# A change to a kernel

A Trainium2 kernel in raw Bass. Each change is traced through the code before it is run; then its result is given, and at the end why.

## The inputs

From the reference program:

~~~python
kernel_name = 'mk_flamingo_gated_d4_seqx_r4_8a89f1'
~~~

The reference program's inputs, by name, type and shape:

~~~text
x: float32 [8, 256, 256]
ctx_768: float32 [8, 256, 192]
mask_BxS_bk0: bool [8, 256]
g_xattn: float32 [4]
g_ffn: float32 [4]
L0_xattn_Wv: float32 [128, 256]
L0_xattn_bv: float32 [128]
L0_xattn_Wt: float32 [128, 192]
L0_xattn_bt: float32 [128]
L0_ffn_router_w: float32 [8, 256]
L0_ffn_router_b: float32 [8]
L0_ffn_w1: float32 [8, 256, 1024]
L0_ffn_b1: float32 [8, 1024]
L0_ffn_w2: float32 [8, 1024, 256]
L0_ffn_b2: float32 [8, 256]
L0_ffn_gamma: float32 [256]
L0_ffn_beta: float32 [256]
L1_xattn_Wq: float32 [256, 256]
L1_xattn_Wkv: float32 [512, 192]
L1_ffn_Wg: float32 [8, 256]
L1_ffn_W1: float32 [8, 682, 256]
L1_ffn_W2: float32 [8, 682, 256]
L1_ffn_W3: float32 [8, 256, 682]
L2_xattn_w_q: float32 [256, 1024]
L2_xattn_w_k: float32 [192, 1024]
L2_xattn_w_v: float32 [192, 1024]
L2_xattn_w_o: float32 [1024, 256]
L2_xattn_b_o: float32 [256]
L2_ffn_gate_w: float32 [8, 256]
L2_ffn_gate_bias: float32 [8]
L2_ffn_w1: float32 [8, 256, 256]
L2_ffn_w3: float32 [8, 256, 256]
L2_ffn_w2: float32 [8, 256, 256]
L2_ffn_sw1: float32 [512, 256]
L2_ffn_sw3: float32 [512, 256]
L2_ffn_sw2: float32 [256, 512]
L3_xattn_Wq: float32 [256, 256]
L3_xattn_bq: float32 [256]
L3_xattn_Wk: float32 [192, 256]
L3_xattn_bk: float32 [256]
L3_xattn_Wv: float32 [192, 256]
L3_xattn_bv: float32 [256]
L3_xattn_Wo: float32 [256, 256]
L3_xattn_bo: float32 [256]
L3_ffn_g_info: float32 [12, 2, 256]
L3_ffn_W_qkv: float32 [256, 768]
L3_ffn_W_proj: float32 [256, 256]
L3_ffn_b_proj: float32 [256]
~~~

## The kernel

This version passes the check below. Parts that the changes do not touch are left out, as marked.

~~~python
import math
from collections import defaultdict
from contextlib import ExitStack
import concourse.bass as bass
from concourse import mybir
F32 = mybir.dt.float32
U8 = mybir.dt.uint8
I32 = mybir.dt.int32
F32R = mybir.dt.float32r
ALU = mybir.AluOpType
ACT = mybir.ActivationFunctionType
AXX = mybir.AxisListType.X
RMAX = bass.bass_isa.ReduceOp.max
P = 128
B, S, D = 8, 256, 256
T = S // P
NT = B * T
DC = D // P
CTX, CK = 192, 96
NH = 16
# ... lines 21 to 23 left out
ROWS = 256
# ... lines 25 to 31 left out
NE = 8
# ... lines 33 to 38 left out
PAIRS = NH // 2
FIRST_ROOM = 5
def by_pool(h):
    return h
# ... lines 43 to 56 stand in the diff
        self.kdim = P if own else CK
        self.top = 50 if own else 48
        self.vs = 17
        self.loads = 160 if own else 96
        self.base = defaultdict(int)
        self.place, self.used = {}, [0] * ROOMS
# ... lines 63 to 82 left out
L2X = Attn("l2x", 64, 0.125)
# ... lines 84 to 87 left out
        self.name, self.f, self.ring, self.cuts, self.slots, self.shared = name, f, ring, cuts, slots, shared
# ... lines 89 to 91 left out
        self.first = NBLK if shared else 0
        self.jobs = [tuple(range(shared))] * self.first + [(shared + k,) for k in range(NE + DYN)]
        self.sets = shared + NE + DYN
# ... lines 95 to 131 left out
L1F = Mix("l1f", F1, 2, (1536, 2816), 14, 0)
L2F = Mix("l2f", F2, 5, (1024,), 14, 2)
# ... lines 134 to 149 left out
        self.k, self.per = 0, per
# ... lines 151 to 154 left out
    def link(self, ins):
        self.k += 1
        ins.then_inc(self.sem, 1)
        self.eng.wait_ge(self.sem, self.base + self.k)
def build(nc, a, out, layers=8):
    ctx = ExitStack()
    with ctx:
# ... lines 162 to 168 left out
        bank = [ctx.enter_context(nc.psum_tensor(f"bank{k}", [P, 512], F32)) for k in range(8)]
        x = sb("x", [P, NT, D])
        ident = sb("ident", [P, P])
# ... lines 172 to 174 left out
        tgx = sb("tgx", [P, 4])
# ... lines 176 to 186 left out
        wo = {s.name: sb(f"wo_{s.name}", [P, DC, D]) for s in (L3X, L3F)}
        bo = {s.name: sb(f"bo_{s.name}", [P, D]) for s in (L2X, L3X, L3F)}
# ... lines 189 to 193 left out
        EW = expert_size(F1)
# ... lines 195 to 229 left out
        ew = under("ew", [P, 2, EW])
# ... lines 231 to 257 left out
        xn = sb("xn", [P, T, D])
        xt = sb("xt", [P, DC, S])
        ct = sb("ct", [CK, 2, S])
# ... lines 261 to 265 left out
        q8 = cut(8 * S).rearrange("p (g s) -> p g s", g=8)
        qT = q8
        kT = cut(8 * S).rearrange("p (g s) -> p g s", g=8)
# ... lines 269 to 274 stand in the diff
        xtb = [xt, xt2]
        guided = 1200
        sq = [arena[:, guided + k * 512:guided + (k + 1) * 512] for k in range(2)]
# ... lines 278 to 300 left out
        tmp = scr[:, 0:D]
        z = scr[:, D:2 * D]
        nmax = sb("nmax", [P, NH + 1, T])
        esum = sb("esum", [P, NH, T])
        rec = sb("rec", [P, NH])
        recs = sb("recs", [P, T, NH])
        idle = sb("idle", [P, 3])
# ... lines 308 to 310 left out
        mhalf = sb("mhalf", [P, 2 * NH]); minus1 = sb("minus1", [P, 2 * T])
        strict = sb("strict", [P, P])
        second = sb("second", [P, NT, NE])
# ... lines 314 to 330 left out
        def xnb(b, t):
            return xn[:, t, :] if b == 0 else on[t][:, :]
        names = ("x_in", "w0_in", "w0f_in", "att_in", "consts", "tanh", "phase", "out_done", "w3_in", "w2a_in", "w2b_in",
                 "xn", "xnT", "xt", "rq", "rd", "zero")
# ... lines 335 to 342 stand in the diff
                   "w0", "w1", "w2", "w3", "w4", "wd0", "wd1", "wd2", "wd3", "wd4", "wh", "ws", "xg0", "xg1", "xg2", "xg3",
                   "ys0", "ys1", "ys2", "ys3", "tp", "xh", "xl", "a", "sil", "hid", "y", "yo", "dve")
        L2F.base.update(L1F.total)
        sm = group("sim", "q", "sq", "qc", "prod", "sums", "sqrt", "dve", "pool")
        pk = group("pk", *L1X.total, "dve", "mr", "mc", "qi", "bv", "bp")
# ... lines 348 to 353 left out
        n_phase = {"l0x": 1, "l0f": 2, "l1x": 3, "l1f": 4, "l2x": 5, "l2f": 6, "l3x": 7, "sim": 8, "l3f": 9}
        order = [["l0x"], ["l0f"], ["l1x"], ["l1f"], ["l2x"], ["l2f"], ["l3x"], ["sim", "l3f"]]
        run = [n for l in order[:layers] for n in l]
        attn = {s.name: s for s in (L2X,)}
        packs = {s.name: s for s in (L1X, L3X, L3F)}
        asked, requests = {}, 0
        for n, one in (("l0x", 1 + B), ("l0f", 1 + B), ("l1x", B), ("l1f", 1), ("l2x", B), ("l2f", 1), ("l3x", B),
                       ("sim", 2)):
            asked[n] = requests
            requests += one
        for n, m in (("l0x", l0x), ("l0f", l0f), ("sim", sm), ("l2x", ph["l2x"])):
            m["asked"] = asked[n]
        mixes = {s.name: s for s in (L1F, L2F)}
        def entries(name, n):
            return n + sum(B for k in n_phase if n_phase[k] < n_phase[name] and k not in packs)
        def entered(name, n):
            return n + (n_phase[name] - 1) * B
        @block.sync
        def _(sp):
            sp.dma_start(x[:, :, :], a["x"].rearrange("b (t p) d -> p (b t) d", p=P)).then_inc(g["x_in"], 16)
            for dst, src in ((w0v[:, :, :], a["w0v"]), (w0t[:, :, :], a["w0t"]), (b0v[:, :], a["b0v"]),
# ... lines 375 to 386 stand in the diff
            contexts("l0x", l0x["ct"], l0x["vt"], 1)
            def load_set(s, w, src, free_up=None, free_down=None):
                n = w - s.shared
                if n < 0:
                    src = src[NE + w, :, :]
                elif n < NE:
                    src = src[n, :, :]
                else:
                    sp.wait_ge(mo["dy"], s.base["dy"] + 1)
                    e = sp.value_load(dyni[0:1, 0, n - NE:n - NE + 1], min_val=0, max_val=NE - 1)
                    src = src[bass.ds(e, 1), :, :].rearrange("o p w -> (o p) w")
                if free_up:
                    sp.wait_ge(mo["a"], free_up)
                for part in range(s.parts):
                    sp.dma_start(weights(ew, s, w, part), src[:, s.columns(part)]).then_inc(mo[s.loaded(w, part)[0]], 16)
                if free_down:
# ... lines 403 to 409 stand in the diff
                m, r, at = mo, rooms[s.name], s.base
                def block(k):
                    e = k - s.first
                    if e < NE:
                        return slice(e * (XROWS // ROWS), e * (XROWS // ROWS) + 1)
                    return bass.ds(sp.value_load(dyni[0:1, 1, e - NE:e - NE + 1], min_val=0, max_val=BLOCKS - 1), 1)
                def rows_for(k):
                    e = k - s.first
                    if e == 0:
                        sp.wait_ge(m["sc"], at["sc"] + 16 * 2 * NT)
                    if e == NE:
                        sp.wait_ge(m["dy"], at["dy"] + 1)
                    if e >= 4:
                        sp.wait_ge(m["tp"], at["tp"] + k - 3)
# ... lines 424 to 441 left out
            def packing(s):
# ... lines 443 to 446 left out
                def maxima(n, c):
                    b, k = s.place[f"m{c}", n]
                    sp.wait_ge(m[f"mf{b}"], at[f"mf{b}"] + k + 1)
                    for j in range(2):
                        r0 = 64 * j + s.top
                        sp.dma_start(qpack[n % 3][r0:r0 + 2, 4 * c:4 * c + 4, :].bitcast(F32),
                                     nmT[c][8 * j:8 * j + 8, :]).then_inc(m[f"nl{c}"], 16)
                def rows_of(pack, hl, j, parts, done):
                    for slot, part in enumerate(parts):
                        r0 = 64 * j + 16 * slot
                        sp.dma_start(pack[r0:r0 + 16, :, :].bitcast(F32), hl[:, part, j, :].bitcast(F32)).then_inc(done, 16)
                def masks_of(n, pack, j, row, done):
                    for t in range(T):
                        r0 = 32 * (n % 2 * T + t) + row
# ... lines 461 to 466 left out
                for n in range(-3, B):
                    ahead = 0 <= n + 2 < B
# ... lines 469 to 479 left out
                    if ahead:
# ... lines 481 to 484 left out
                        sp.wait_ge(m["ks"], at["ks"] + 2 * n + 6)
# ... lines 486 to 494 left out
            if "l1x" in run:
                packing(L1X)
            if "l1f" in run:
# ... lines 498 to 505 stand in the diff
            if "l3f" in run:
                packing(L3F)
            sp.wait_ge(g["phase"], len(run))
            sp.dma_start(out.rearrange("b (t p) d -> p (b t) d", p=P), x[:, :, :]).then_inc(g["out_done"], 16)
            sp.wait_ge(g["out_done"], 16)
        @block.gpsimd
        def _(pool):
            nc.gpsimd.memset(ident[:, :], 0.0).then_inc(g["consts"], 1)
# ... lines 514 to 520 left out
            nc.gpsimd.memset(mhalf[:, :], -0.5).then_inc(g["consts"], 1)
            nc.gpsimd.memset(minus1[:, :], -1.0).then_inc(g["consts"], 1)
# ... lines 523 to 573 left out
            def root(m, k, out_, in_, power):
                pool.wait_ge(g["rq"], m["asked"] + k)
                nc.gpsimd.tensor_tensor(out_, in_, power, ALU.pow).then_inc(g["rd"], 1)
# ... lines 577 to 610 left out
                def filled(what, n):
                    b, k = s.place[what, n]
                    pool.wait_ge(m[f"mf{b}"], at[f"mf{b}"] + k + 1)
# ... lines 614 to 692 left out
                    for sem_, jobs, pairs in (("w2b_in", 22, later2[2:4]), ("w2a_in", 23, later2[0:2])):
# ... lines 694 to 699 left out
            def gather(s, n):
                m, at = mo, s.base
                if n >= 3:
                    pool.wait_ge(m["ga"], at["ga"] + n - 2)
                for t in range(T):
                    for w in range(2):
                        nc.gpsimd.indirect_dma_start(
                            rooms[s.name].back[n % 3][:, w, t, :], None, all_rows,
                            bass.IndirectOffsetOnAxis(ap=sli[:, w, n * T + t:n * T + t + 1], axis=0))\
                            .then_inc(m[f"gt{n % 3}"], 16)
            for name in run:
# ... lines 711 to 725 left out
                elif name == "sim":
                    root(sm, 1, rstda[:, :], rstda[:, :], mhalf[:, 0:NT])
                    root(sm, 2, ss[:, 0:NH], ss[:, 0:NH], mhalf[:, 0:NH])
                    pool.wait_ge(sm["dve"], SIM_STEPS_BEFORE)
# ... lines 730 to 755 stand in the diff
        @block.vector
        def _(dve):
            V = nc.vector
            stt, ts, tt = V.scalar_tensor_tensor, V.tensor_scalar, V.tensor_tensor
            def root(m, k, ins):
                ins.then_inc(g["rq"], 1)
                dve.wait_ge(g["rd"], m["asked"] + k)
# ... lines 763 to 772 left out
            def stats_of(n):
                for t in range(T):
                    ins = V.bn_stats(bsta[:, n * T + t, :], x[:, n * T + t, :])
                return ins
# ... lines 777 to 785 left out
            def normalise(n, b):
                for t in range(T):
                    r = bass.ds(n * T + t, 1)
                    ts(xnb(b, t), x[:, n * T + t, :], mva[:, r, 0], rstda[:, r],
                       ALU.subtract, ALU.mult).then_inc(g["xn"], 1)
            def add_to_x(n, t, branch, scalar):
                return stt(x[:, n * T + t, :], branch, scalar, x[:, n * T + t, :], ALU.mult, ALU.add)
            def similarity():
# ... lines 794 to 797 left out
                def finish(n, b):
                    dve.wait_ge(l0x["rows"], n + 1)
                    for t in range(T):
                        ch.link(ts(tmp, bank[5][:, 0:S], norms[:, t:t + 1], 1.0 / COS_EPS, ALU.mult, ALU.min))
                        ch.link(tt(tmp, bank[2 + b][:, t * S:(t + 1) * S], tmp, ALU.mult))
                        ch.link(add_to_x(n, t, tmp, tgx[:, 0:1]))
                    V.memset(idle[:, 1:2], 0.0).then_inc(l0x["fin"], 1)
# ... lines 805 to 820 left out
            def feed_forward():
# ... lines 822 to 824 left out
                def step(n, b, first, last):
# ... lines 826 to 833 left out
                    V.memset(idle[:, 1:2], 0.0).then_inc(l0f["yc"], 1)
# ... lines 835 to 841 left out
                V.memset(idle[:, 0:1], 0.0).then_inc(g["phase"], 1)
            def add_rows(ch, s, n):
                m, at = mo, s.base
                dve.wait_ge(m[f"gt{n % 3}"], at[f"gt{n % 3}"] + 16 * 2 * T * (n // 3 + 1))
                for w in range(2):
                    for t in range(T):
                        r = n * T + t
                        ins = stt(x[:, r, :], rooms[s.name].back[n % 3][:, w, t, :], gw[:, w, r:r + 1], x[:, r, :],
                                  ALU.mult, ALU.add)
                    ch.link(ins)
                V.memset(idle[:, 0:1], 0.0).then_inc(m["ga"], 1)
            def attention(s, gi):
# ... lines 854 to 859 stand in the diff
                    V.memset(idle[:, 0:1], 0.0)
                    for t in range(T):
# ... lines 862 to 924 stand in the diff
                ch = Chain(dve, m["dve"], at["dve"])
                gate = (tgf if s.own else tgx)[:, gi:gi + 1]
                def made(what, n):
                    b, k = s.place[what, n]
                    dve.wait_ge(m[f"mp{b}"], at[f"mp{b}"] + k + 1)
                    return bank[FIRST_ROOM + b], m[f"mf{b}"]
                def filled(what, n):
                    b, k = s.place[what, n]
                    dve.wait_ge(m[f"mf{b}"], at[f"mf{b}"] + k + 1)
                def statistics(n):
                    for t in range(T):
                        ins = V.bn_stats(bst[:, t, :], x[:, n * T + t, :])
                    ch.link(ins)
                    for t in range(T):
                        ins = V.bn_aggr(mv[:, t, :], bst[:, t, :])
                    ch.link(ins)
                    ts(rstd[:, :], mv[:, :, 1], LN_EPS, None, ALU.add).then_inc(g["rq"], 1)
                def normal(n):
                    if n > 0:
                        made("xT", n - 1)
                    if not s.own:
                        dve.wait_ge(g["rd"], asked[s.name] + n + 1)
                    for t in range(T):
                        r = n * T + t
                        mean, scale = (mva[:, r, 0:1], rstda[:, r:r + 1]) if s.own else (mv[:, t, 0:1], rstd[:, t:t + 1])
                        ts(xn[:, t, :], x[:, r, :], mean, scale, ALU.subtract, ALU.mult).then_inc(g["xn"], 1)
                def maximum(n, h):
                    c, j, r = h // 8, h % 2, h % 8 // 2
                    dve.wait_ge(m["s"], at["s"] + n * NH + h + 1)
                    V.tensor_reduce(nmf[:, c, :, j, r], bank[h % 2][:, :].rearrange("p (t k) -> p t k", t=T),
                                    AXX, ALU.max, negate=True).then_inc(m["mx"], 1)
# ... lines 956 to 1013 left out
                def finish(n):
                    src, done = made("y", n)
                    dve.wait_ge(m["xb"], at["xb"] + n + 1)
                    rows = x[:, n * T:(n + 1) * T, :]
                    stt(rows, src[:, :].rearrange("p (t d) -> p t d", t=T), gate, rows, ALU.mult, ALU.add).then_inc(done, 1)
# ... lines 1019 to 1202 left out
            def guide():
# ... lines 1204 to 1213 left out
                def step(n, b, first, last):
# ... lines 1215 to 1218 left out
                    heads = bass.ds(n * T * NH, T * NH)
# ... lines 1220 to 1224 left out
                    V.tensor_reduce(ssq[:, heads], by_head(sq[b]), AXX, ALU.add).then_inc(sm["qc"], 1)
# ... lines 1226 to 1279 left out
        def _(act):
            A = nc.scalar.activation
            def copy(dst, src):
                return A(dst, src, ACT.Copy)
            def turned(name, n, b=0, first_bank=6):
                act.wait_ge(g["xnT"], entries(name, n) + 1)
                copy(xtb[b][:, :, :], bank[first_bank + b][:, :].rearrange("p (c s) -> p c s", c=DC))\
                    .then_inc(g["xt"], 1)
            def similarity():
                turned("l0x", 0)
                def step(n, b, first, last):
# ... lines 1291 to 1293 left out
                    for k, bias in enumerate((b0v, b0t)):
                        A(qT[:, k, :], bank[k][:, 0:S], ACT.Identity, bias=bias[:, 0:1]).then_inc(l0x["vtc"], 1)
                    for k, bias in enumerate((b0v, b0t)):
                        A(kT[:, k, :], bank[k][:, 0:S], ACT.Square, bias=bias[:, 0:1]).then_inc(l0x["vtc"], 1)
                steps(act, step)
            def feed_forward():
                turned("l0f", 0, 0, 4)
                def step(n, b, first, last):
                    for j in range(F0 // P):
                        act.wait_ge(l0f["h"], n * (F0 // P) + j + 1)
                        A(hid0[:, j, :], bank[j % 4][:, 0:S], ACT.Relu, bias=b01[:, j:j + 1]).then_inc(l0f["hc"], 1)
                    if not last:
                        turned("l0f", n + 1, 1 - b, 4)
# ... lines 1307 to 1355 stand in the diff
                    b, k = s.place[what, n]
                    act.wait_ge(m[f"mp{b}"], at[f"mp{b}"] + k + 1)
                    return bank[FIRST_ROOM + b], m[f"mf{b}"]
                def halves(t):
                    return t[:, :].rearrange("p (c s) -> p c s", c=2)
                def turned(n):
# ... lines 1362 to 1364 left out
                    copy(xt[:, :, :], halves(src)).then_inc(done, 1)
                def projected(what, n, dst, used, bias):
                    if n > 0:
                        act.wait_ge(m[used], at[used] + 2 * n)
# ... lines 1369 to 1375 left out
                def values(n):
                    src, done = made("v", n)
                    copy(v16[n % 4][:, :, :].rearrange("p t (h e) -> p t h e", h=NH)[:, :, :, 0:16],
                         src[:, :].rearrange("p (t h e) -> p t h e", t=T, h=NH)).then_inc(done, 1)
# ... lines 1380 to 1384 left out
                def gathered(n, f):
                    act.wait_ge(m["pv"], at["pv"] + n * 4 + 2 * f + 2)
                    if n > 0 and f == 0:
                        made("z1", n - 1)
                    copy(oT16[:, 2 * f:2 * f + 2, :], halves(bank[4])).then_inc(m["oc"], 1)
                def exponent(n, h):
                    i = n * NH + h
                    act.wait_ge(m["st"], at["st"] + i + 1)
                    if i >= 8:
                        act.wait_ge(m["pv"], at["pv"] + (i - 8) // 4 + 1)
                    A(pT16[i % 8][:, :], bank[2 + h % 2][:, :], ACT.Exp, scale=s.qscale).then_inc(m["e"], 1)
# ... lines 1396 to 1424 left out
                for n in range(-3, B + 1):
                    ahead = 0 <= n + 3 < B
# ... lines 1427 to 1521 left out
        def _(pe):
            mm, tr = nc.tensor.matmul, nc.tensor.transpose
# ... lines 1524 to 1568 left out
            def feed_forward():
                nj = F0 // P
                turn("l0f", 0, 0, 4)
                def step(n, b, first, last):
                    pe.wait_ge(g["xt"], entries("l0f", n) + 1)
# ... lines 1574 to 1585 left out
                    for t in range(T):
                        for j in range(nj):
                            ins = mm(bank[6 + t][:, 0:D], hid0[:, j, t * P:(t + 1) * P], w02[:, j, :],
                                     start=j == 0, stop=j == nj - 1)
                        ins.then_inc(l0f["y"], 1)
                steps(pe, step)
# ... lines 1592 to 1703 stand in the diff
                keyed = xT16 if s.own else cT16
                def room(what, n):
                    b, k = s.place[what, n]
                    if at[f"mf{b}"] + k > 0:
                        pe.wait_ge(m[f"mf{b}"], at[f"mf{b}"] + k)
                    return bank[FIRST_ROOM + b], m[f"mp{b}"]
                def filled(what, n):
                    b, k = s.place[what, n]
                    pe.wait_ge(m[f"mf{b}"], at[f"mf{b}"] + k + 1)
                def turned(n):
                    pe.wait_ge(g["xn"], entered(s.name, n) * T + T)
# ... lines 1715 to 1782 left out
                def values(n, gr):
# ... lines 1784 to 1817 left out
                def finish(n):
                    filled("w", n)
                    to, done = room("y", n)
                    for t in range(T):
                        for c in range(DC):
                            ins = mm(to[:, t * D:(t + 1) * D], onT[:, t * DC + c, :], wo[s.name][:, c, :],
                                     start=c == 0, stop=c == DC - 1)
                    ins.then_inc(done, 1)
# ... lines 1826 to 2036 left out
    shared = [(n["L2_ffn_sw1"][F2 * e:F2 * e + F2], n["L2_ffn_sw3"][F2 * e:F2 * e + F2],
               n["L2_ffn_sw2"][:, F2 * e:F2 * e + F2]) for e in range(2)]
    we2 = np.stack([per_expert(n["L2_ffn_w1"][e], n["L2_ffn_w3"][e], n["L2_ffn_w2"][e]) for e in range(NE)]
                   + [per_expert(*t) for t in shared])
# ... lines 2041 to 2073 left out
~~~

## The check

Each version is built for the chip and then run in the instruction-level simulator with its race detector on. The run must end, and the outputs must be finite and agree with the reference within bounds. A version can fail by a data race, a semaphore race, a deadlock, NaN or inf, wrong values, a read of memory that it has not written, or a refusal by the build. The simulator fills memory that was never written with NaN and refuses most reads of bytes that still belong to an earlier tile.

## Change 1, to the kernel above

~~~diff
--- before.py
+++ after.py
@@ -43,14 +43,18 @@
 class Attn:
     def __init__(self, name, d, qscale):
         self.name, self.d, self.qscale = name, d, qscale
-        self.rows, self.per = 64, P // 64
-        self.groups = NH // self.per
+        self.groups = NH // 2
         self.width = NH * d
         self.kdim, self.kt = CK, 2
-        self.qjobs = self.groups // 2
-        self.vjobs = T * self.width // 512
-        self.jobs = [j % 7 for j in range(12)]
-        self.fills = self.groups // 2
+        self.units = [("xT", "k0"), ("q0", "q1"), ("q2", "q3"), ("k1", "k2"), ("y", "y"), ("k3", "v0"), ("v1", "v2"),
+                      ("v3", None)]
+        self.place, used = {}, 0
+        for n in range(-1, B + 1):
+            for what in [u for pair in self.units for u in pair if u]:
+                at = n - 1 if what == "y" else n + 1
+                if 0 <= at < B and (what, at) not in self.place:
+                    self.place[what, at] = used
+                    used += 1
 class Packed:
     def __init__(self, name, qscale, mask=False, bias=False, clip=False, proj=False, own=False):
         self.name, self.qscale, self.mask, self.bias, self.clip, self.proj, self.own = name, qscale, mask, bias, clip, proj, own
@@ -269,6 +273,11 @@
         v = cut(T * NH * 64).rearrange("p (t n) -> p t n", t=T)
         prob = [cut(512) for _ in range(5)]
         probT = [cut(512) for _ in range(6)]
+        spare = ew[:, :, :].rearrange("p u w -> p (u w)")
+        prob.append(spare[:, 0:512])
+        qTb = [qT, spare[:, 512:512 + 8 * S].rearrange("p (g s) -> p g s", g=8)]
+        kTb = [kT, spare[:, 512 + 8 * S:512 + 16 * S].rearrange("p (g s) -> p g s", g=8)]
+        vb = [v, spare[:, 512 + 16 * S:512 + 16 * S + T * NH * 64].rearrange("p (t n) -> p t n", t=T)]
         oTs = cut(8 * S).rearrange("p (g s) -> p g s", g=8)
         on = [sb(f"on{t}", [P, D]) for t in range(T)]
         xt2 = arena[:, ARENA - DC * S:ARENA].rearrange("p (c s) -> p c s", c=DC)
@@ -335,8 +344,7 @@
         g = {n: sem(n) for n in names}
         def group(p, *ns):
             return {n: sem(f"{p}_{n}") for n in ns}
-        ph = {"l2x": group("l2x", "ct", "q", "k", "v", "qc", "kc", "vc", "s", "mx", "e", "pT", "pTc", "pv", "oc", "dve",
-                           "y", "yr", "pn", "psum")}
+        ph = {"l2x": group("l2x", "ct", "mp", "mf", "s", "mx", "e", "pT", "pTc", "pv", "oc", "dve", "pn", "psum")}
         l0x = group("l0x", "fin", "ct", "vt", "vtc", "dots", "dg", "rows", "dve")
         l0f = group("l0f", "yc", "h", "hc", "y", "dve")
         mo = group("mo", "lg", "gd", "gx", "rk", "mk", "sl", "dy", "sc", "gt0", "gt1", "gt2", "ga",
@@ -375,12 +383,10 @@
                              (b0t[:, :], a["b0t"]), (gates_x[:, :], a["g_xattn"].partition_broadcast(P)),
                              (gates_f[:, :], a["g_ffn"].partition_broadcast(P))):
                 sp.dma_start(dst, src).then_inc(g["w0_in"], 16)
-            def contexts(name, sem_in, sem_used, per, sets=None):
+            def contexts(name, sem_in, sem_used, per):
                 if n_phase[name] > 1:
                     sp.wait_ge(g["phase"], n_phase[name] - 1)
                 sp.dma_start(ct[:, :, :], a["ctxT"][0, :, :, :]).then_inc(sem_in, 16)
-                if sets:
-                    first_experts(sets, a["we2"])
                 with sp.Fori(1, B) as n:
                     sp.wait_ge(sem_used, n * per)
                     sp.dma_start(ct[:, :, :], a["ctxT"][n, :, :, :]).then_inc(sem_in, 16)
@@ -403,7 +409,7 @@
                     sp.wait_ge(mo["y"], free_down)
                 sp.dma_start(set_of(ew, s, w)[:, s.up:], src[:, s.up:]).then_inc(mo[s.down_loaded(w)[0]], 16)
             def first_experts(s, src):
-                sp.wait_ge(g["phase"], n_phase[s.name] - 1 - (1 if s.shared else 0))
+                sp.wait_ge(g["phase"], n_phase[s.name] - 1)
                 for w in range(s.ring):
                     load_set(s, w, src)
             def experts(s, src):
@@ -498,8 +504,14 @@
                 first_experts(L1F, a["we1"])
                 experts(L1F, a["we1"])
             if "l2x" in run:
-                contexts("l2x", ph["l2x"]["ct"], ph["l2x"]["v"], L2X.vjobs, L2F if "l2f" in run else None)
+                m = ph["l2x"]
+                sp.wait_ge(g["phase"], n_phase["l2x"] - 1)
+                for n in range(B):
+                    if n > 0:
+                        sp.wait_ge(m["mp"], L2X.place["v3", n - 1] + 1)
+                    sp.dma_start(ct[:, :, :], a["ctxT"][n, :, :, :]).then_inc(m["ct"], 16)
             if "l2f" in run:
+                first_experts(L2F, a["we2"])
                 experts(L2F, a["we2"])
             if "l3x" in run:
                 packing(L3X)
@@ -730,26 +742,28 @@
                     nc.gpsimd.partition_all_reduce(ss[:, 2:4], ss[:, 0:2], P, RMAX).then_inc(sm["pool"], 1)
                 else:
                     m = ph[name]
-                    def normalise(n, ahead):
+                    def normalise(i):
+                        pool.wait_ge(m["e"], 2 * i + 2)
+                        p = i % PAIRS
+                        sums = esum[:, 2 * p:2 * p + 2, :]
+                        nc.gpsimd.tensor_tensor(sums, sums, minus1[:, :].rearrange("p (h t) -> p h t", t=T), ALU.pow)\
+                            .then_inc(m["psum"], 1)
+                        pool.wait_ge(m["psum"], i + 1)
+                        for j in range(2):
+                            p3 = prob[(2 * i + j) % 6].rearrange("p (t k) -> p t k", t=T)
+                            nc.gpsimd.tensor_tensor(p3, p3, esum[:, 2 * p + j, :].rearrange("p (t o) -> p t o", o=1)
+                                                    .broadcast_to([P, T, S]), ALU.mult).then_inc(m["pn"], 1)
+                    for n in range(3):
+                        gather(L1F, n)
+                    for n in range(2):
+                        root(m, n + 1, rstd[:, :], rstd[:, :], mhalf[:, 0:T])
+                    for n in range(B):
                         for p in range(PAIRS):
-                            pool.wait_ge(m["e"], n * NH + 2 * p + 2)
-                            sums = esum[:, 2 * p:2 * p + 2, :]
-                            nc.gpsimd.tensor_tensor(sums, sums, minus1[:, :].rearrange("p (h t) -> p h t", t=T), ALU.pow)\
-                                .then_inc(m["psum"], 1)
-                            pool.wait_ge(m["psum"], n * PAIRS + p + 1)
-                            for h in (2 * p, 2 * p + 1):
-                                p3 = prob[h % 5].rearrange("p (t k) -> p t k", t=T)
-                                nc.gpsimd.tensor_tensor(p3, p3, esum[:, h, :].rearrange("p (t o) -> p t o", o=1)
-                                                        .broadcast_to([P, T, S]), ALU.mult).then_inc(m["pn"], 1)
-                            if p == 0 and ahead:
-                                root(m, n + 2, rstd[:, :], rstd[:, :], mhalf[:, 0:T])
-                    gather(L1F, 0)
-                    gather(L1F, 1)
-                    root(m, 1, rstd[:, :], rstd[:, :], mhalf[:, 0:T])
-                    for n in range(B):
-                        normalise(n, n < B - 1)
-                        if n + 2 < B:
-                            gather(L1F, n + 2)
+                            normalise(n * PAIRS + p)
+                            if p == 5 and n + 2 < B:
+                                root(m, n + 3, rstd[:, :], rstd[:, :], mhalf[:, 0:T])
+                        if n + 3 < B:
+                            gather(L1F, n + 3)
                     pool.wait_ge(mo["ga"], L1F.base["ga"] + B)
                     for dst, src in later:
                         pool.dma_start(dst, src).then_inc(g["w3_in"], 16)
@@ -854,6 +868,7 @@
                 m = ph[s.name]
                 ch = Chain(dve, m["dve"])
                 def statistics(n):
+                    add_rows(ch, L1F, n)
                     for t in range(T):
                         ins = V.bn_stats(bst[:, t, :], x[:, n * T + t, :])
                     ch.link(ins)
@@ -862,63 +877,60 @@
                         ins = V.bn_aggr(mv[:, t, :], bst[:, t, :])
                     ch.link(ins)
                     ts(rstd[:, :], mv[:, :, 1], LN_EPS, None, ALU.add).then_inc(g["rq"], 1)
-                def front(n):
+                def normal(n):
                     dve.wait_ge(g["rd"], m["asked"] + n + 1)
-                    dve.wait_ge(g["xnT"], entries(s.name, n))
+                    if n > 0:
+                        dve.wait_ge(m["mp"], s.place["xT", n - 1] + 1)
                     for t in range(T):
                         ts(xn[:, t, :], x[:, n * T + t, :], mv[:, t, 0:1], rstd[:, t:t + 1],
                            ALU.subtract, ALU.mult).then_inc(g["xn"], 1)
-                def projected(n):
-                    for j in range(s.qjobs):
-                        dve.wait_ge(m["q"], n * s.qjobs + j + 1)
-                        src = bank[s.jobs[j]][:, :].rearrange("p (k s) -> p k s", k=2)
-                        ts(qT[:, 2 * j:2 * j + 2, :], src, s.qscale, None, ALU.mult).then_inc(m["qc"], 1)
-                def maximum(n, h):
-                    dve.wait_ge(m["s"], n * NH + h + 1)
-                    V.tensor_reduce(nmax[:, h, :], bank[h % 3][:, :].rearrange("p (t k) -> p t k", t=T),
+                def evict(what, n):
+                    dve.wait_ge(m["mp"], s.place[what, n] + 1)
+                    if what == "y":
+                        for t in range(T):
+                            ch.link(tt(tmp, bank[7][:, t * S:(t + 1) * S], bo[s.name][:, :], ALU.add))
+                            ins = add_to_x(n, t, tmp, tgx[:, gi:gi + 1])
+                            if t < T - 1:
+                                ch.link(ins)
+                        ins.then_inc(m["mf"], 1)
+                    else:
+                        j = int(what[1])
+                        ts(qTb[n % 2][:, 2 * j:2 * j + 2, :], bank[7][:, :].rearrange("p (k s) -> p k s", k=2), s.qscale, None,
+                           ALU.mult).then_inc(m["mf"], 1)
+                def maximum(i, j):
+                    h = 2 * i + j
+                    dve.wait_ge(m["s"], h + 1)
+                    V.tensor_reduce(nmax[:, h % NH, :], bank[h % 3][:, :].rearrange("p (t k) -> p t k", t=T),
                                     AXX, ALU.max, negate=True).then_inc(m["mx"], 1)
-                def turned_weights(n, k):
-                    dve.wait_ge(m["pT"], n * NH + k + 1)
+                def turned_weights(k):
+                    dve.wait_ge(m["pT"], k + 1)
                     if k >= 6:
-                        dve.wait_ge(m["pv"], n * s.groups + (k - 6) // s.per + 1)
+                        dve.wait_ge(m["pv"], (k - 6) // 2 + 1)
                     V.tensor_copy(probT[k % 6][:, :], bank[3 + k % 2][:, :]).then_inc(m["pTc"], 1)
-                def heads(n, ahead):
-                    for p in range(1, PAIRS + 2):
-                        for h in (2 * p, 2 * p + 1):
-                            if p < PAIRS:
-                                maximum(n, h)
-                        for h in (2 * p, 2 * p + 1):
-                            if p >= 2:
-                                turned_weights(n, h - 4)
-                        if p == 2 and ahead:
-                            add_rows(ch, L1F, n + 1)
-                            statistics(n + 1)
-                        if n == B - 1 and 2 <= p < 2 + (B - 1):
-                            stats_of(p - 2)
-                        if p == 4 and ahead:
-                            front(n + 1)
-                def finish(n):
-                    for t in range(T):
-                        dve.wait_ge(m["y"], n * T + T)
-                        ch.link(tt(tmp, bank[7][:, t * S:(t + 1) * S], bo[s.name][:, :], ALU.add))
-                        if t == T - 1:
-                            V.memset(idle[:, 1:2], 0.0).then_inc(m["yr"], 1)
-                        ch.link(add_to_x(n, t, tmp, tgx[:, gi:gi + 1]))
-                V.memset(idle[:, 2:3], 0.0).then_inc(m["yr"], 1)
-                add_rows(ch, L1F, 0)
                 statistics(0)
-                front(0)
-                projected(0)
-                for h in range(2):
-                    maximum(0, h)
-                for n in range(B - 1):
-                    heads(n, True)
-                    projected(n + 1)
-                    for h in range(2):
-                        maximum(n + 1, h)
-                    finish(n)
-                heads(B - 1, False)
-                finish(B - 1)
+                normal(0)
+                statistics(1)
+                normal(1)
+                for n in range(-1, B + 1):
+                    for p in range(PAIRS):
+                        i = n * PAIRS + p
+                        first, second = [(u, n - 1 if u == "y" else n + 1) for u in s.units[p]]
+                        if 0 <= n < B:
+                            maximum(i, 0)
+                            maximum(i, 1)
+                        if first in s.place and first[0][0] == "q":
+                            evict(*first)
+                        if 2 <= i < 2 + B * PAIRS:
+                            turned_weights(2 * i - 4)
+                            turned_weights(2 * i - 3)
+                        if second in s.place and second[0][0] in "qy":
+                            evict(*second)
+                        if p == 4 and 0 <= n and n + 2 < B:
+                            statistics(n + 2)
+                        if p == 6 and 0 <= n and n + 2 < B:
+                            normal(n + 2)
+                        if n == B - 1 and p > 0:
+                            stats_of(p - 1)
                 V.memset(idle[:, 0:1], 0.0).then_inc(g["phase"], 1)
             def packing(s, gi):
                 m, at = pk, s.base
@@ -1307,49 +1319,47 @@
                 steps(act, step)
             def attention(s):
                 m = ph[s.name]
-                def front(n):
-                    act.wait_ge(g["xnT"], entries(s.name, n) + 1)
-                    copy(xt[:, :, :], bank[7][:, :].rearrange("p (c s) -> p c s", c=DC)).then_inc(g["xt"], 1)
-                def projected(n):
-                    for j in range(s.qjobs):
-                        act.wait_ge(m["k"], n * s.qjobs + j + 1)
-                        copy(kT[:, 2 * j:2 * j + 2, :],
-                             bank[s.jobs[s.qjobs + j]][:, :].rearrange("p (k s) -> p k s", k=2)).then_inc(m["kc"], 1)
-                    for j in range(s.vjobs):
-                        act.wait_ge(m["v"], n * s.vjobs + j + 1)
-                        copy(v[:, j // 2, (j % 2) * 512:(j % 2 + 1) * 512], bank[s.jobs[2 * s.qjobs + j]][:, :])\
-                            .then_inc(m["vc"], 1)
-                def gathered(n, f):
-                    act.wait_ge(m["pv"], n * s.groups + 2 * f + 2)
-                    copy(oTs[:, 2 * f:2 * f + 2, :], bank[5 + f % 2][:, :].rearrange("p (k s) -> p k s", k=2))\
+                def evict(what, n):
+                    act.wait_ge(m["mp"], s.place[what, n] + 1)
+                    halves = bank[7][:, :].rearrange("p (k s) -> p k s", k=2)
+                    if what == "xT":
+                        ins = copy(xt[:, :, :], halves)
+                    elif what[0] == "k":
+                        j = int(what[1])
+                        ins = copy(kTb[n % 2][:, 2 * j:2 * j + 2, :], halves)
+                    else:
+                        j = int(what[1])
+                        ins = copy(vb[n % 2][:, j // 2, (j % 2) * 512:(j % 2 + 1) * 512], bank[7][:, :])
+                    ins.then_inc(m["mf"], 1)
+                def exponent(h):
+                    act.wait_ge(m["mx"], h + 1)
+                    if h >= 6:
+                        act.wait_ge(m["pT"], h - 5)
+                    if h >= NH:
+                        act.wait_ge(m["pn"], h - NH + 1)
+                    for t in range(T):
+                        ins = A(prob[h % 6][:, t * S:(t + 1) * S], bank[h % 3][:, t * S:(t + 1) * S], ACT.Exp,
+                                bias=nmax[:, h % NH, t:t + 1], accum_out=esum[:, h % NH, t:t + 1])
+                    ins.then_inc(m["e"], 1)
+                def gathered(f):
+                    act.wait_ge(m["pv"], 2 * f + 2)
+                    if f % 4 == 0 and f >= 4:
+                        act.wait_ge(m["mp"], s.place["y", f // 4 - 1] + 1)
+                    copy(oTs[:, 2 * (f % 4):2 * (f % 4) + 2, :], bank[5 + f % 2][:, :].rearrange("p (k s) -> p k s", k=2))\
                         .then_inc(m["oc"], 1)
-                def exponent(n, h):
-                    act.wait_ge(m["mx"], n * NH + h + 1)
-                    if h >= 5:
-                        act.wait_ge(m["pT"], n * NH + h - 4)
-                    for t in range(T):
-                        ins = A(prob[h % 5][:, t * S:(t + 1) * S], bank[h % 3][:, t * S:(t + 1) * S], ACT.Exp,
-                                bias=nmax[:, h, t:t + 1], accum_out=esum[:, h, t:t + 1])
-                    ins.then_inc(m["e"], 1)
-                def heads(n):
-                    for p in range(1, PAIRS + 4):
-                        for h in (2 * p, 2 * p + 1):
-                            if p < PAIRS:
-                                exponent(n, h)
-                        if p == 5 and n < B - 1:
-                            front(n + 1)
-                        if p >= 5 and p % 2 == 1:
-                            gathered(n, (p - 5) // 2)
-                front(0)
-                projected(0)
-                for h in range(2):
-                    exponent(0, h)
-                for n in range(B - 1):
-                    heads(n)
-                    projected(n + 1)
-                    for h in range(2):
-                        exponent(n + 1, h)
-                heads(B - 1)
+                for n in range(-1, B + 1):
+                    for p in range(PAIRS):
+                        i = n * PAIRS + p
+                        first, second = [(u, n - 1 if u == "y" else n + 1) for u in s.units[p]]
+                        if first in s.place and first[0][0] in "xkv":
+                            evict(*first)
+                        if 0 <= n < B:
+                            exponent(2 * i)
+                            exponent(2 * i + 1)
+                        if i >= 5 and i % 2 == 1 and (i - 5) // 2 < 4 * B:
+                            gathered((i - 5) // 2)
+                        if second in s.place and second[0][0] in "xkv":
+                            evict(*second)
             def packing(s):
                 m, at = pk, s.base
                 def made(what, n):
@@ -1592,112 +1602,97 @@
             def attention(s):
                 m = ph[s.name]
                 w_q, w_k, w_v = wq[s.name], wk[s.name], wv[s.name]
-                def front(n):
-                    pe.wait_ge(g["xn"], entered(s.name, n) * T + T)
-                    for t in range(T):
-                        for c in range(DC):
-                            ins = tr(bank[7][:, c * S + t * P:c * S + (t + 1) * P], xn[:, t, c * P:(c + 1) * P],
-                                     ident[:, :])
-                    ins.then_inc(g["xnT"], 1)
-                def project(n):
-                    pe.wait_ge(g["xt"], entries(s.name, n) + 1)
-                    pe.wait_ge(m["ct"], n * 16 + 16)
-                    for w, what, kt_, of, mk in ((w_q, "q", DC, xt, 0), (w_k, "k", s.kt, ct, 1)):
-                        for j in range(s.qjobs):
-                            job = mk * s.qjobs + j
-                            if job >= 7:
-                                pe.wait_ge(m["qc"], n * s.qjobs + job - 6)
-                            for k in range(2):
-                                gr = 2 * j + k
-                                dst = bank[s.jobs[job]][:, k * S:(k + 1) * S]
-                                for c in range(kt_):
-                                    ins = mm(dst, w[:, c, gr * P:(gr + 1) * P], of[:, c, :], start=c == 0, stop=c == kt_ - 1)
-                            ins.then_inc(m[what], 1)
-                    if n == 0:
-                        pe.wait_ge(g["w2b_in"], 16 * 2)
-                    for j in range(s.vjobs):
-                        job = 2 * s.qjobs + j
-                        if job - 7 < s.qjobs:
-                            pe.wait_ge(m["qc"], n * s.qjobs + job - 6)
-                        else:
-                            pe.wait_ge(m["kc"], n * s.qjobs + job - 6 - s.qjobs)
-                        t, c0 = j // 2, (j % 2) * 512
+                def filled(what, n):
+                    pe.wait_ge(m["mf"], s.place[what, n] + 1)
+                def unit(what, n, t=None):
+                    k = s.place[what, n]
+                    if k > 0 and not t:
+                        pe.wait_ge(m["mf"], k)
+                    if what == "xT":
+                        pe.wait_ge(g["xn"], entered(s.name, n) * T + T)
+                        for u in range(T):
+                            for c in range(DC):
+                                ins = tr(bank[7][:, c * S + u * P:c * S + (u + 1) * P], xn[:, u, c * P:(c + 1) * P], ident[:, :])
+                    elif what == "y":
+                        if t == 0:
+                            pe.wait_ge(m["oc"], 4 * n + 4)
+                        for c in range(s.groups):
+                            ins = mm(bank[7][:, t * S:(t + 1) * S], oTs[:, c, t * P:(t + 1) * P], wo[s.name][:, c, :],
+                                     start=c == 0, stop=c == s.groups - 1)
+                    elif what[0] == "v":
+                        j = int(what[1])
+                        u, c0 = j // 2, (j % 2) * 512
+                        if n == 0 and j == 0:
+                            pe.wait_ge(g["w2b_in"], 16 * 2)
                         for c in range(s.kt):
-                            ins = mm(bank[s.jobs[job]][:, :], ct[:, c, t * P:(t + 1) * P], w_v[:, c, c0:c0 + 512],
+                            ins = mm(bank[7][:, :], ct[:, c, u * P:(u + 1) * P], w_v[:, c, c0:c0 + 512],
                                      start=c == 0, stop=c == s.kt - 1)
-                        ins.then_inc(m["v"], 1)
+                    else:
+                        j = int(what[1])
+                        w, of, kt_ = (w_q, xt, DC) if what[0] == "q" else (w_k, ct, s.kt)
+                        if what[0] == "q":
+                            filled("xT", n)
+                        elif j == 0:
+                            pe.wait_ge(m["ct"], n * 16 + 16)
+                        for k2 in range(2):
+                            gr = 2 * j + k2
+                            for c in range(kt_):
+                                ins = mm(bank[7][:, k2 * S:(k2 + 1) * S], w[:, c, gr * P:(gr + 1) * P], of[:, c, :],
+                                         start=c == 0, stop=c == kt_ - 1)
+                    if what != "y" or t == T - 1:
+                        ins.then_inc(m["mp"], 1)
                 def scores(n, p):
-                    if p >= 1:
-                        pe.wait_ge(m["e"], n * NH + 2 * p - 1)
+                    i = n * PAIRS + p
+                    if i >= 1:
+                        pe.wait_ge(m["e"], 2 * i - 1)
+                    if p == 0:
+                        filled("v3", n)
                     for t in range(T):
                         for j in range(2):
                             r0 = 64 * j
-                            ins = mm(bank[(2 * p + j) % 3][:, t * S:(t + 1) * S], qT[r0:r0 + 64, p, t * P:(t + 1) * P],
-                                     kT[r0:r0 + 64, p, :], start=True, stop=True)
+                            ins = mm(bank[(2 * i + j) % 3][:, t * S:(t + 1) * S], qTb[n % 2][r0:r0 + 64, p, t * P:(t + 1) * P],
+                                     kTb[n % 2][r0:r0 + 64, p, :], start=True, stop=True)
                             if t == T - 1:
                                 ins.then_inc(m["s"], 1)
-                def turn_probs(n, k):
-                    pe.wait_ge(m["pn"], n * NH + k + 1)
-                    if k == 0:
-                        pe.wait_ge(m["yr"], n + 1)
+                def turn_probs(k):
+                    pe.wait_ge(m["pn"], k + 1)
                     if k >= 2:
-                        pe.wait_ge(m["pTc"], n * NH + k - 1)
+                        pe.wait_ge(m["pTc"], k - 1)
                     for kt in range(T):
                         for t in range(T):
                             c0 = (kt * T + t) * P
                             ins = tr(bank[3 + k % 2][:, c0:c0 + P],
-                                     prob[k % 5][:, t * S + kt * P:t * S + (kt + 1) * P], ident[:, :])
+                                     prob[k % 6][:, t * S + kt * P:t * S + (kt + 1) * P], ident[:, :])
                     ins.then_inc(m["pT"], 1)
-                def values(n, gr):
-                    pe.wait_ge(m["pTc"], n * NH + (gr + 1) * s.per)
-                    if gr == 0:
-                        pe.wait_ge(m["vc"], (n + 1) * s.vjobs)
-                    if gr >= 4 and gr % 2 == 0:
-                        pe.wait_ge(m["oc"], n * s.fills + gr // 2 - 1)
+                def values(i):
+                    n, gr = i // PAIRS, i % PAIRS
+                    pe.wait_ge(m["pTc"], 2 * i + 2)
+                    if i >= 4 and i % 2 == 0:
+                        pe.wait_ge(m["oc"], i // 2 - 1)
                     for kt in range(T):
-                        for j in range(s.per):
-                            h = gr * s.per + j
-                            r0 = j * s.rows
-                            ins = mm(bank[5 + gr // 2 % 2][r0:r0 + s.d, gr % 2 * S:(gr % 2 + 1) * S],
-                                     v[:, kt, h * s.d:(h + 1) * s.d], probT[h % 6][:, kt * S:(kt + 1) * S],
+                        for j in range(2):
+                            h, r0 = 2 * gr + j, 64 * j
+                            ins = mm(bank[5 + i // 2 % 2][r0:r0 + s.d, i % 2 * S:(i % 2 + 1) * S],
+                                     vb[n % 2][:, kt, h * s.d:(h + 1) * s.d], probT[(2 * i + j) % 6][:, kt * S:(kt + 1) * S],
                                      start=kt == 0, stop=kt == T - 1)
                     ins.then_inc(m["pv"], 1)
-                def first_heads(n):
-                    pe.wait_ge(m["qc"], (n + 1) * s.qjobs)
-                    pe.wait_ge(m["kc"], (n + 1) * s.qjobs)
-                    pe.wait_ge(m["vc"], (n + 1) * s.vjobs)
-                    scores(n, 0)
-                def heads(n, ahead):
-                    for p in range(1, PAIRS + 3):
-                        if p < PAIRS:
-                            scores(n, p)
-                        if 0 <= p - 2 < PAIRS:
-                            turn_probs(n, 2 * p - 4)
-                            turn_probs(n, 2 * p - 3)
-                        if p == 4 and ahead:
-                            front(n + 1)
-                        if 0 <= p - 3 < PAIRS:
-                            values(n, p - 3)
-                def finish(n):
-                    pe.wait_ge(m["oc"], (n + 1) * s.fills)
-                    for t in range(T):
-                        for c in range(s.groups):
-                            ins = mm(bank[7][:, t * S:(t + 1) * S], oTs[:, c, t * P:(t + 1) * P],
-                                     wo[s.name][:, c, :], start=c == 0, stop=c == s.groups - 1)
-                        ins.then_inc(m["y"], 1)
                 pe.wait_ge(g["phase"], n_phase[s.name] - 1)
                 pe.wait_ge(g["w2a_in"], 16 * 2)
-                front(0)
-                project(0)
-                first_heads(0)
-                for n in range(B - 1):
-                    heads(n, True)
-                    pe.wait_ge(m["oc"], (n + 1) * s.fills)
-                    project(n + 1)
-                    first_heads(n + 1)
-                    finish(n)
-                heads(B - 1, False)
-                finish(B - 1)
+                for n in range(-1, B + 1):
+                    for p in range(PAIRS):
+                        i = n * PAIRS + p
+                        first, second = [(u, n - 1 if u == "y" else n + 1) for u in s.units[p]]
+                        if 0 <= n < B:
+                            scores(n, p)
+                        if first in s.place:
+                            unit(*first, 0 if first[0] == "y" else None)
+                        if 2 <= i < 2 + B * PAIRS:
+                            turn_probs(2 * i - 4)
+                            turn_probs(2 * i - 3)
+                        if second in s.place:
+                            unit(*second, 1 if second[0] == "y" else None)
+                        if 3 <= i < 3 + B * PAIRS:
+                            values(i - 3)
             def packing(s):
                 m, at = pk, s.base
                 w_q, w_k, w_v = w16[s.name]
~~~

### Trace

1. Hunks in order.
 - `Attn`: new `units` and `place`, numbering each fill of bank 7.
 - Buffers: `spare` over `ew` gives `prob[5]`, `qTb[1]`, `kTb[1]`, `vb[1]`.
 - Semaphores of l2x: `q,k,v,qc,kc,vc,y,yr` go, `mp` and `mf` come.
 - SP: `contexts` loses `sets`. `first_experts` waits one phase later. l2x has its own `ct` loop.
 - Pool: flat pair index, six probs, three gathers ahead, roots two batches ahead.
 - DVE: `normal`, `evict`, flat `maximum` and `turned_weights`.
 - ACT: `evict`, flat `exponent` and `gathered`.
 - PE: `unit`, `filled`, flat loop. `front`, which incremented `g["xnT"]`, goes. So does ACT's `front`, which incremented `g["xt"]`.

2. `place`. Round n=-1 numbers xT,k0,q0,q1,q2,q3,k1,k2,k3,v0..v3 of batch 0 as 0..12. `y` there would be batch -2 and is skipped. Round 0 numbers batch 1 as 13..25. Round 1 puts `y,0` between k2 and k3 of batch 2. Rounds 7 and 8 hold only `y` 6 and `y` 7. `(None, n+1)` is never a key, so `second[0][0]` is safe.

3. Can `mf`, incremented by both ACT and DVE, be met by the wrong increment? A unit starts after `pe.wait_ge(m["mf"], k)`, and its evictor waits on `mp` at `place + 1`. Increment k+1 therefore follows unit k, which follows increment k. The increments are totally ordered. `y` at t=1 skips the wait, but no other unit comes between the two halves of `y`, and `mp` rises only at t=1.

4. Do the score banks hold? `scores` for pair i writes banks 2i%3 and (2i+1)%3, whose last heads were 2i-3 and 2i-2. `pe.wait_ge(m["e"], 2 * i - 1)` covers both. Banks 3 and 4: `pTc >= k-1` covers head k-2. Banks 5 and 6: `values(4)` waits `oc >= 1` and `values(6)` waits `oc >= 2`, which match the fills.

5. Are prob, sums and weight slots reused safely? Exponent h waits `pT >= h-5`, so head h-6 has been turned out of slot h%6. It also waits `pn >= h-15` before rewriting `esum[h%16]`. `turned_weights(k)` waits `pv >= (k-6)//2+1`. `gathered(4)` waits on `mp` for `y` of batch 0 before rewriting `oTs`. These hold.

6. Double buffers: `q0` of n+1 is written after round n's `maximum` has seen `s`, which PE raises after round n-1's scores. `vb` of n+1 first changes at p=5, after `values(8n-1)` was issued at i=8n+2 and before the `mp` of v0; the Trainium skill's TensorE page says matmuls complete in program order. `scores` at p=0 waits on `filled("v3", n)`, which covers q, k and v.

7. Space of `spare`: 512+4096+2048 = 6656 words. `expert_size` is left out. No total can be formed from printed lines, and no fault shows.
 `ew` used to be filled during l2x. Its loads now wait for phase 5, after the last `y` eviction, so they do not meet `spare`.

8. Does the l2x loop run through? At pair i PE needs `e >= 2i-1` (ACT, i-1), `pn >= 2i-2` (Pool pair i-2) and `pTc >= 2i-4` (DVE, i-1). ACT at odd i needs `pv >= i-3`, from PE iteration i-1. `y,0` at i=12 needs `oc >= 4`, from `gathered(3)` at i=11.
 Root n+3 follows Pool pair p=5, and DVE needs it at p=6. Last trips: `gathered(31)` at i=67, then `y,7` at i=68. No cycle appears within the phase.

9. `stats_of(6)` in round 7 reads rows whose last `add_to_x` is not linked. That add is at p=4. At p=7 `maximum` waits on `s`, whose chain goes through `e >= 125` and `mx`, raised by later DVE work of p=6, so an order exists.

10. Waits and increments that went with the removed blocks. Old PE `front` had `ins.then_inc(g["xnT"], 1)` per batch, and old ACT `front` had `.then_inc(g["xt"], 1)`. In the new code `unit` ends in `ins.then_inc(m["mp"], 1)` and `evict` in `ins.then_inc(m["mf"], 1)`. During l2x neither `g["xnT"]` nor `g["xt"]` is incremented any more, so each is 8 short after the phase.

11. Who still counts those 8? `entries` is not in the diff: `n + sum(B for k in n_phase if n_phase[k] < n_phase[name] and k not in packs)`. `packs` holds L1X, L3X and L3F only, and l2x remains in `attn`. So `entries("l2f", 0)` is l0x+l0f+l1f+l2x = 32.
 Before the change, ACT in l2x waited `xnT >= entries("l2x", n) + 1` = 25 at n=0. That could be met only if l0x, l0f and l1f contributed 24. So the Mix phase of l1f takes part in `xnT`, and likewise in `xt` through PE's old `project` wait.

12. Follow it into l2f, the same `Mix` class. On entry `xnT` and `xt` are both 24. PE's first turn makes `xnT` 25. A consumer asking `entries("l2f", 0) + 1` = 33 is not released, so ACT does not copy, `xt` stays at 24, and PE's wait for `xt` 33 does not end either. Even all eight batches would bring only 32.
 The Mix code itself is left out; the count it must match is fixed by step 11. `sim`, numbered later, would be short by the same 8 if it uses `entries`.

13. Does something compensate? `g["xn"]` does not suffer: `normal` still increments it T per batch, which `entered` expects. For `xnT` and `xt` no added line increments, and no line takes l2x out of `entries`. Default `layers=8` includes l2f.

14. Weighing. The pipeline of l2x itself closes at each place checked, and its data hazards have waits. The bookkeeping of the shared counters does not: l2x is counted as 8 entries but adds none. That stall is independent of schedule and comes at the first batch after l2x. The forecast is a deadlock.

Verdict before the run: it deadlocks (chance of passing: 4 in 100).

### Result

The version failed with a data race.

~~~text
RaceCondition: Single-core race (core 0)
READ(x) without proper synchronization with prior op WRITE(x) which is DVE instruction #1360, but this READ is only synchronized with DVE instructions through #1359.
Prior Instruction I-7238 : DVE TensorScalarPtr wait:S[l2x_dve]>=56 out=[dt.float32@x_set+3840:[[4096, 128], [1, 256]]] in=[dt.float32@scr_set:[[1024, 128], [1, 256]], dt.float32@tgx_set+2:[[4, 128], [1, 1]], dt.float32@x_set+3840:[[4096, 128], [1, 256]]] op0=AluOpType.mult reverse0=False op1=AluOpType.add reverse1=False apply_transpose=False is_tensor_scalar_addr=False is_scalar_tensor_tensor=True is_tensor_tensor_scan=False negate_second_output=False  update:S[l2x_mf]++1
Current Instruction I-7241 : DVE BNStats out=[dt.float32@bsta_set+90:[[96, 128], [1, 6]]] in=[dt.float32@x_set+3840:[[4096, 128], [1, 256]]]  update:S[mo_dve]++1
~~~

## Trying a fix

The message pairs the write with `l2x_mf` and the BNStats read with `mo_dve`. Offset 3840 is row 15, batch 7, t=1; 90 is 15*6 in `bsta`. The write waits for `l2x_dve` 56 = 8*4+8*3, all links, so nothing on DVE counts this add, #1360. The new `evict` replaced the old `ch.link(add_to_x(...))` by `ins.then_inc(m["mf"], 1)`. `stats_of` reaches batch 6 in the loop; batch 7 is likely read in l2f, with no wait. DVE must wait for `mf` 112, the count after `y` 7, before leaving; waiting there orders every later reader. Earlier batches keep step 9's kind of order. Steps 10 to 12 name a separate slip: `entries` still counts eight l2x entries that nobody makes. It must leave out `attn` too.

~~~diff
--- before.py
+++ after.py
@@ -374,5 +374,5 @@
         mixes = {s.name: s for s in (L1F, L2F)}
         def entries(name, n):
-            return n + sum(B for k in n_phase if n_phase[k] < n_phase[name] and k not in packs)
+            return n + sum(B for k in n_phase if n_phase[k] < n_phase[name] and k not in packs and k not in attn)
         def entered(name, n):
             return n + (n_phase[name] - 1) * B
@@ -932,4 +932,5 @@
                         if n == B - 1 and p > 0:
                             stats_of(p - 1)
+                dve.wait_ge(m["mf"], s.place["y", B - 1] + 1)
                 V.memset(idle[:, 0:1], 0.0).then_inc(g["phase"], 1)
             def packing(s, gi):
~~~

`place` numbers 14 fills for each of 8 batches, so `mf` ends at exactly 112 with the add in question, and the wait can end and covers it. With l2x left out, `entries("l2f", 0)` is 24, the value both counters hold. The risk lies in the left-out Mix and guide code: a count formed without `entries`, or a buffer order that the old counters gave. A pass is likely. Chance of passing: 82 in 100.

The patched version passed the check.

The run confirms that both hunks together pass; neither was tested alone, so a stall without the `entries` hunk is likely but not proven, and the patched version was not run on a chip. The wait is a real order and keeps the whole pipeline of the change. "DVE must wait for `mf` 112, the count after `y` 7, before leaving" is too strict: a wait in l2f, ahead of DVE's first read of batch 7, would also serve.

## Why change 1 failed

The deciding rule is that DVE's program order does not make a read after a write safe; the Trainium skill's VectorE page gives it. The old `finish` kept it through the wait inside each `ch.link`. The page also measured that one intervening DVE op removes the stale read. The phase memset stands between this pair, so harm on a chip is doubtful and not settled.

For the second slip the rule is that a target on a running counter may include only increments that some phase still makes. Before the change, PE's and ACT's `front` supplied those of l2x.

The trace in hindsight. Step 9 asked the right question of the wrong batch. It closed batch 6 through `s`, `e` and `mx`, and that chain holds. It did not ask who next reads batch 7, which has no later `maximum`, although `stats_of(p - 1)` stops at 6. The removed link beside the new `ins.then_inc(m["mf"], 1)` showed a lost wait, while step 10 listed lost increments only on `xnT` and `xt`. Step 14's "its data hazards have waits" is therefore false.

Steps 10 to 13 recount `entries` correctly: 32 expected, 24 supplied. The patched version takes l2x out of that sum, so it lacks the slip. The stall that the trace forecast was not seen, because the race stopped the run first; it stays likely, since the Mix code is left out.

To carry over. When a chained DVE write is changed to signal another semaphore, check that DVE's next read of those bytes still comes after an explicit drain or a wait that covers the write: a wait on the new semaphore, or on another whose count is reached only after the write. Include the last trip and the phase that follows.
